# A change to a kernel

A Trainium2 kernel in raw Bass. Each change is traced through the code before it is run; then its result is given, and at the end why.

## The inputs

The reference program's inputs, by name, type and shape:

~~~text
x: float32 [4, 512, 512]
ctx_2048: float32 [4, 1024, 512]
g_xattn: float32 [1]
g_ffn: float32 [1]
L0_xattn_wq: float32 [512, 512]
L0_xattn_bq: float32 [512]
L0_xattn_wkv: float32 [1024, 512]
L0_xattn_bkv: float32 [1024]
L0_xattn_wp: float32 [512, 512]
L0_xattn_bp: float32 [512]
L0_ffn_gate_w: float32 [512, 1536]
L0_ffn_up_w: float32 [512, 1536]
L0_ffn_down_w: float32 [1536, 512]
L0_ffn_gate_scale: float32 [1536]
L0_ffn_up_scale: float32 [1536]
L0_ffn_down_scale: float32 [512]
~~~

## The kernel

This version passes the check below. Parts that the changes do not touch are left out, as marked.

~~~python
from contextlib import ExitStack
import numpy as np
import concourse.bass as bass
from concourse import mybir
ALU = mybir.AluOpType
ACT = mybir.ActivationFunctionType
AX = mybir.AxisListType
F32 = mybir.dt.float32
F16 = mybir.dt.float16
BF16 = mybir.dt.bfloat16
U16 = mybir.dt.uint16
P = 128
B, N, C = 4, 512, 512
M = 1024
H, DH = 16, 32
F = 1536
HG = P // DH
G = H // HG
CT, NT, MT, FT = C // P, N // P, M // P, F // P
SCALE = 1.0 / float(np.sqrt(DH))
EPS = 1e-5
ROUND = 1.5 * 2.0 ** 23
CMAX = 60000.0
FREE_RING, HEAD_RING = (0, 1, 2, 3), (0, 4, 5, 1, 2, 3)
O_BANK, DEN_BANK, PAIR = 4, 5, 6
DIFF, DIFF0 = 4, 2
# ... lines 27 to 37 stand in the diff
              + [f"PROJ{t}" for t in range(NT)] + [f"X2T{c}" for c in range(CT)])
CHAIN = (["V0"] + CHAIN_LAST[0:5] + ["V1", "V2", "V3"] + CHAIN_LAST[5:9] + ["V4"] + CHAIN_LAST[9:13]
         + ["V5", "V6", "V7"] + TURNED + CHAIN_LAST[13:])
PARTS = 2 * NT
# ... lines 42 to 49 stand in the diff
SINGLES = len(DIFFS) - _first
UNIT_MIDS0.update({SINGLES + 2: [("W", 0, 0)], SINGLES + 3: [("W", 1, 0)]})
UNIT_STEPS0[1] = UNIT_STEPS0[1] + [("K", 2, 0)]
UNIT_STEPS0[7] = UNIT_STEPS0[7] + [("K", 3, 0)]
UNIT_LIST0 = [s for u in range(G * MT) for s in UNIT_MIDS0.get(u, []) + UNIT_STEPS0[u]]
def slot(n):
    g, i = divmod(n, PARTS)
    turned = [("S", g - 1, 0)] if i == 1 and g else []
    halved = [("K", 0, 0)] if n == 0 else [("K", g + 1, 0)] if i == 1 and g < G - 1 else []
    before = [("R",) + DIFFS[n - 1][1:]] if n else []
    return turned + before + halved + DIFFS[n:n + 1] if n else halved + DIFFS[:1]
DOWN_AT = {"DOWN0": (2, 6, 10), "DOWN1": (2, 6, 10), "DOWN2": (2, 6), "DOWN3": (1, 8)}
DOWN_AT_LATE = {"DOWN0": (1, 4, 7, 10)}
def beside_products(gates, downs):
    places = [f"K{n}" for n in range(2, 8)] + [f"GU{k}" for k in gates] + [n for n in downs for _ in downs[n]]
    assert len(places) == len(DIFFS) + 2
    steps = {}
    for n, name in enumerate(places):
        steps.setdefault(name, []).append(slot(n) if n <= len(DIFFS) else [("S", G - 1, 0)])
# ... lines 69 to 73 left out
def ffn_seq(b):
    seq = []
    for name in GU_SEQ + (DOWN_SEQ[:1] if b == B - 2 else DOWN_SEQ):
        tops = [f"TOP{s[1]}" for part in AHEAD[b].get(name, []) for s in part if s[0] == "S"]
# ... lines 78 to 88 left out
D_BANK = [{n: k % 8 if k < len(CHAIN) else FREE_RING[(k - len(CHAIN)) % 4] for k, n in enumerate(seq)}
          for seq in D_SEQ[:B - 1]]
_banks = (0, 1, 2, 3, 4, 5, 7, 0, 1, 2, 3, 4, 6, 5, 7, 0)
D_BANK.append({n: _banks[k] if k < len(_banks) else (k + 1) % 8 for k, n in enumerate(D_SEQ[B - 1])})
AHEAD_UNITS = ((11, 13, 15, 17, 19) + tuple(range(SINGLES, SINGLES + 8)), (3,) + tuple(range(8, 25)))
AHEAD_EARLY = (2, 2)
STREAM0 = [s for n in A_SEQ0 for part in STEPS0.get(n, []) for s in part] + UNIT_LIST0
assert [s for s in STREAM0 if s[0] == "D"] == DIFFS
STREAM0 = [s for s in STREAM0 if s[0] in "RSW"]
STREAM = [("R",) + s[1:] for s in DIFFS]
# ... lines 99 to 107 left out
assert _frees == B * len(DIFFS)
UNITS = G * MT
P_RING = (2, 3)
ADDED = (tuple(range(MT - 1)),) * G
ADD_HEADS = 2
ADD_PARTS = HG // ADD_HEADS
ADD_UNITS = [g * MT + t for g in range(G) for t in ADDED[g][1:]]
CTX_CHUNK = 128
CHUNKS = M // CTX_CHUNK
CHUNKS_BY_GATES = ((1, 2, 4, 5, 7, 8, 10, 11),) * 2
# ... lines 118 to 124 stand in the diff
WP_UNITS, WP_ROWS = (0, 1, 3, 4, 6, 7, 9), (6, 9)
W_VARIANCE = 16
W_ALL = 28
# ... lines 128 to 130 left out
assert W_EARLY + sum(W_UNITS) + W_LATE == W_STEPS
W_AHEAD = {"keys1": 5, "shift0": 8, "queries1": 10, "shift1": 13, "stack2": 15, "shift2": 17, "stack3": 19,
           "shift3": 23, "residual": 30}
W_STACK = {2: (15, 15, 15, 15, 15, 16), 3: (19, 19, 19, 20, 20, 22)}
DOWN_FREE = 6
# ... lines 136 to 150 stand in the diff
def hi_count(b, name):
    return b * len(HI_SEQ) + (HI_SEQ0 if b == 0 else HI_SEQ).index(name) + 1
def by_dve(name):
    return name[:2] not in ("OQ", "GU", "SX", "XT")
# ... lines 155 to 167 left out
def copies_count(b, name):
    return b * X_COPIES + TURNED.index(name) + 1
# ... lines 170 to 173 left out
def added(b, u):
    return b > 0 and u % MT in ADDED[u // MT]
def add_count(b, u, j):
    at = u + 1 if u % MT == 0 else u
# ... lines 178 to 197 left out
class Steps:
    def __init__(self, eng, sem):
        self.eng, self.sem, self.n = eng, sem, 0
    def mark(self, ins):
        ins.then_inc(self.sem, 1)
        self.n += 1
        return self.n
    def wait(self, n):
        self.eng.wait_ge(self.sem, n)
def build(nc, ctxT, x, wq, wkvT, wp, gate_w, up_w, down_w, bqT, bkT, bv, bp, gsT, usT, ds,
          g_x, g_f, out):
    with ExitStack() as ctx:
        def sb(name, shape, dt=F32):
            return ctx.enter_context(nc.sbuf_tensor(name, shape, dt))
        def sem(name):
            return ctx.enter_context(nc.semaphore(name))
        ps = ctx.enter_context(nc.psum_tensor("ps", [P, 8, 512], F32))
# ... lines 215 to 237 left out
        sw_q = sb("sw_q", [P, CT])
        sw_p = sb("sw_p", [P, CT])
        small = sb("small", [P, 64])
# ... lines 241 to 256 left out
        xs = sb("xs", [P, NT, C])
        xq = sb("xq", [P, NT, C], BF16)
# ... lines 259 to 274 left out
        x2T = xs[:, :, :].rearrange("p t n -> p (t n)").bitcast(F16).rearrange("p (s c n) -> p s c n", s=2, c=CT)
        tmp = qst[:, 1, :, :].rearrange("p j n -> p (j n)").bitcast(F32).rearrange("p (s n) -> p s n", s=2)
        fus = xq[:, :, :].rearrange("p t n -> p (t n)").bitcast(F32).rearrange("p (s n) -> p s n", s=2)
# ... lines 278 to 281 left out
        bv_rows = r1[0:DH + 1, 3, 0:C // 2].bitcast(F16)
        ones = r1[0:DH + 1, 3, C // 2:C // 2 + P // 2].bitcast(F16)
        sx_bc = r1[:, 0, :]
# ... lines 285 to 289 left out
        xqT = r1[:, 8:10, :].rearrange("p a n -> p (a n)").bitcast(BF16).rearrange("p (c n) -> p c n", c=CT)
# ... lines 291 to 295 left out
        wst = w_up[:, :, :].rearrange("p c f -> p (c f)").bitcast(F32)[:, 0:CT * C].rearrange("p (t c) -> p t c", t=CT)
        wrows = w_down[:, 0:CT, :].bitcast(BF16)
        wdiag = w_down[:, CT:CT + 2, :].rearrange("p a n -> p (a n)").bitcast(F32)
        wkst = vv[:, :, :].rearrange("p (c a) n -> p c (a n)", c=CT)
        cst = r1[:, 0:8, :].rearrange("p (c a) n -> p c (a n)", c=CT)
# ... lines 301 to 308 stand in the diff
            sem("pool_setup"), sem("dve_setup"), sem("act_setup"), sem("pe_setup"), sem("split_hi"), sem("pre_step"))
        w_loaded = [sem("w_loaded0"), sem("w_loaded1"), sem("w_loaded2"), sem("w_loaded3")]
        rows_set = sem("rows_set")
        bv_set, v_out = sem("bv_set"), sem("v_out")
        w_mask, w_magnitude, w_done, w_step = sem("w_mask"), sem("w_magnitude"), sem("w_done"), sem("w_step")
        ctx_in = [sem("ctx_in0"), sem("ctx_in1"), sem("ctx_in2")]
        ctx_hi_done, ctx_ready = sem("ctx_hi_done"), sem("ctx_ready")
        xs_in, xn_ready, x_in, x_biased, stored, x_done = (
            sem("xs_in"), sem("xn_ready"), sem("x_in"), sem("x_biased"), sem("stored"), sem("x_done"))
        a_full, a_free, a_hi, qt_ready = sem("a_full"), sem("a_free"), sem("a_hi"), sem("qt_ready")
        dve_step, var_ready, rstd_ready = sem("dve_step"), sem("var_ready"), sem("rstd_ready")
        xq_ready, diag_ready, oy_ready, oq_ready, oqt_copied, x2_ready = (
            sem("xq_ready"), sem("diag_ready"), sem("oy_ready"), sem("oq_ready"), sem("oqt_copied"), sem("x2_ready"))
        stack_in = [sem("stack_in0"), sem("stack_in1")]
        m_full, m_free, crow_ready = sem("m_full"), sem("m_free"), sem("crow_ready")
        kdiff_ready, diff_full, diff_kept = sem("kdiff_ready"), sem("diff_full"), sem("diff_kept")
        s_full, exp_done, p_used = sem("s_full"), sem("exp_done"), sem("p_used")
        p_dve, acc_read = sem("p_dve"), sem("acc_read")
        o_full, o_out, den_out = sem("o_full"), sem("o_out"), sem("den_out")
        d_full, d_free, x2_hi, silu_done, fu_ready, f_hi, f_ready = (
            sem("d_full"), sem("d_free"), sem("x2_hi"), sem("silu_done"), sem("fu_ready"),
            sem("f_hi"), sem("f_ready"))
        def bank(n, rows=P, dt=F32):
            v = ps[0:rows, n, :]
            return v if dt == F32 else v.bitcast(dt)
        def kept(b, n):
            return kept0[n % 2] if b == 0 else kept1[:, 2 * (n % 2):2 * (n % 2) + 2, :]
        def f2_at(b, part, i):
            if b < B - 2:
                return f2[:, part, i, :]
            k, n = divmod(part * FT + i, 2 * CT)
# ... lines 340 to 345 stand in the diff
            return x_last[:, t, :] if b == B - 1 else xres[:, t, :]
        def crow_rows(g):
            return crow[g // 2 * DH:g // 2 * DH + HG, g % 2, :]
# ... lines 349 to 355 left out
        def down_steps(tiles):
            rows = down_w.rearrange("(c p) f -> p c f", p=P)
            for c in tiles:
# ... lines 359 to 364 left out
        assert len(w_steps) == W_STEPS
        block = ctx.enter_context(nc.Block())
        @block.sync
# ... lines 368 to 380 stand in the diff
                             (bv_bc[:, :], bv.partition_broadcast(P)), (bp_bc[:, :], bp.partition_broadcast(P)),
                             (ds_bc[:, :], ds.partition_broadcast(P))):
                sp.dma_start(dst, src).then_inc(consts_in, 16)
# ... lines 384 to 396 left out
            sp.wait_ge(rows_ready, CT)
            sp.dma_start(wst, wp.rearrange("(t p) c -> p t c", p=P)).then_inc(wp_in, 16)
            def stack(dst_of, sources, g, upto=(0, 0, 0)):
                for dst4, src in enumerate(sources):
# ... lines 401 to 421 left out
            def load_x(b):
                sp.dma_start(xs[:, :, :], x[b].rearrange("(t p) c -> p t c", p=P)).then_inc(xs_in, 16)
# ... lines 424 to 426 left out
            sp.wait_ge(a_free, a_free_count("K1"))
            stack(kst, (khi, khi, klo), 0)
            sp.wait_ge(a_free, a_free_count("Q0"))
            stack(qst, (qhi, qlo, qhi), 0)
            load_weights(W_AHEAD["keys1"])
            sp.wait_ge(a_free, a_free_count("K3"))
# ... lines 433 to 437 left out
            sp.wait_ge(a_free, a_free_count("Q1"))
# ... lines 439 to 441 left out
            for b in range(B):
                for g in range(2, G):
                    if b == 0:
                        load_weights(W_AHEAD[f"stack{g}"])
                    sp.wait_ge(s_full, exp_count(b, (g - 1) * MT - 1, HG - 1))
# ... lines 447 to 457 left out
                if b < B - 1:
                    sp.wait_ge(d_free, d_free_count(b, "Q0"))
# ... lines 460 to 488 left out
        def _(pool):
            nc.gpsimd.memset(identf[:, :], 0.0).then_inc(pool_setup, 1)
            nc.gpsimd.memset(esel[:, :, :], 0.0).then_inc(pool_setup, 1)
            nc.gpsimd.memset(zero[:, :], 0.0).then_inc(pool_setup, 1)
            pool.wait_ge(pool_setup, 1)
            nc.gpsimd.affine_select(out=identf[:, :], in_=identf[:, :], compare_op=ALU.not_equal, fill=1.0,
                                    base=0, pattern=[[-1, P]], channel_multiplier=1).then_inc(pool_setup, 1)
            nc.gpsimd.memset(onesf[:, :], 1.0).then_inc(pool_setup, 1)
            nc.gpsimd.memset(mhalf[:, :], -0.5).then_inc(pool_setup, 1)
            pool.wait_ge(pool_setup, 4)
            nc.gpsimd.tensor_copy(identb[:, :], identf[:, :]).then_inc(pool_setup, 1)
# ... lines 500 to 504 left out
            def split_ctx(b, c):
# ... lines 506 to 508 left out
                cols = slice(c * CTX_CHUNK, (c + 1) * CTX_CHUNK)
# ... lines 510 to 516 left out
            def inverse_deviation(n, tiles=slice(0, NT)):
                pool.wait_ge(var_ready, n)
                nc.gpsimd.tensor_tensor(rstd[:, tiles], mv[:, tiles, 1], mhalf[:, tiles], ALU.pow).then_inc(rstd_ready, 1)
            nc.gpsimd.memset(minus[:, :], -1.0).then_inc(rows_set, 1)
            pool.wait_ge(pool_setup, 7)
            for g in range(G):
                nc.gpsimd.memset(esel[:, g, g:g + 1], 1.0).then_inc(rows_set, 1)
            def round_weights(k):
                w, mag = w_in[W_BUFFER[k]], w_mag[W_BUFFER[k]]
                pool.wait_ge(w_magnitude, k + 1)
                nc.gpsimd.tensor_tensor(w, w, mag, ALU.add).then_inc(w_step, 1)
# ... lines 528 to 539 stand in the diff
            nc.gpsimd.memset(bv_rows[:, :], 0.0).then_inc(bv_set, 1)
            pool.wait_ge(consts_in, 5 * 16)
            for n, row in enumerate((0, DH)):
                pool.wait_ge(bv_set, 2 + n)
                nc.gpsimd.tensor_tensor(bv_rows[row:row + 1, :], bv_bc[row:row + 1, :],
                                        zero[row:row + 1, 0:1].broadcast_to([1, C]), ALU.add).then_inc(bv_set, 1)
# ... lines 546 to 557 left out
            def first_units():
                for k in range(W_STEPS - W_LATE):
                    if k == W_EARLY:
                        pool.wait_ge(a_full, a_count(f"V{MT - 1}"))
                        load_ctx(1, 0)
                    if k == w_at["up", 0, 0]:
                        pool.wait_ge(rows_ready, 2 * CT)
# ... lines 565 to 575 left out
            for b in range(B):
# ... lines 577 to 585 left out
                else:
                    for h in range(2):
                        inverse_deviation(variance_of_x2(b) + h, slice(2 * h, 2 * h + 2))
                if b == 0:
                    for k in range(W_STEPS - W_LATE + W_CHAIN, W_STEPS):
# ... lines 591 to 604 left out
                for c in range(len(CHUNKS_BY_GATES[b]) if ahead else CHUNKS, CHUNKS):
                    chunk(b + 2, c)
        @block.scalar
        def _(act):
# ... lines 609 to 619 stand in the diff
                for t in tiles:
                    act.wait_ge(dve_setup, base + 6 + 2 * (t + 1))
                    nc.scalar.activation(wrows[:, t, :], wst[:, t, :], ACT.Copy, bias=-ROUND).then_inc(rows_ready, 1)
            def x_turned(full, count_of, bank_of):
                act.wait_ge(full, count_of("SX"))
                nc.scalar.copy(sx_bc, bank(bank_of("SX"))).then_inc(x_copied, 1)
                for c in range(CT):
                    act.wait_ge(full, count_of(f"XT{c}"))
                    nc.scalar.copy(xqT[:, c, :], bank(bank_of(f"XT{c}"), dt=BF16)[:, 0:N]).then_inc(x_copied, 1)
            def q_half(n, ct):
                act.wait_ge(qt_ready, n * CT + ct + 1)
                nc.scalar.activation(qhi[:, ct, :], qt[:, ct % 2, :], ACT.Identity,
                                     bias=bq_c[:, ct:ct + 1]).then_inc(a_hi, 1)
            def k_half(full, count, bank_no, n):
                ct, half = divmod(n, 2)
                act.wait_ge(full, count)
                nc.scalar.activation(khi[:, ct, half * 512:(half + 1) * 512], bank(bank_no),
                                     ACT.Identity, bias=bk_c[:, ct:ct + 1]).then_inc(a_hi, 1)
            def first_k_halves(names):
# ... lines 639 to 650 stand in the diff
                    "p (c n) -> p c n", c=2)).then_inc(wq_turned, 1)
# ... lines 652 to 659 stand in the diff
                for s in steps:
                    if s[0] != "D":
                        continue
                    n, first_bank = DIFFS.index(s), diff_bank(b, s)
                    act.wait_ge(diff_full, diff_count(b, s))
                    if n >= 2:
                        act.wait_ge(m_free, FREE_AFTER[b, ("R",) + DIFFS[n - 2][1:]])
                    nc.scalar.activation(kept(b, n), ps[:, first_bank:first_bank + 2, :], ACT.Relu,
                                         scale=2.0).then_inc(diff_kept, 1)
            for c in range(CT):
                if c == CT - 1:
# ... lines 671 to 677 stand in the diff
                    act.wait_ge(a_full, a_count(name))
                    nc.scalar.copy(vv[:, int(name[1:]), :], bank(A_BANK[name])).then_inc(v_out, 1)
            def projection_weights(u):
                if u in WP_ROWS:
                    half = WP_ROWS.index(u)
                    integer_rows(DVE_WP, range(2 * half, 2 * half + 2))
                if ("W", 0, 0) in UNIT_MIDS0.get(u, []):
                    act.wait_ge(consts_in, 5 * 16)
                    act.wait_ge(act_setup, 1)
                    nc.scalar.activation(bp_bc[:, :], bp_bc[:, :], ACT.Copy, scale=tg_c[:, 0:1]).then_inc(act_setup, 1)
                    nc.scalar.activation(ds_bc[:, :], ds_bc[:, :], ACT.Copy, scale=tg_c[:, 1:2]).then_inc(act_setup, 1)
                    act.wait_ge(pe_setup, 2)
                    for half in range(2):
                        nc.scalar.copy(wpT[:, 2 * half:2 * half + 2, :], bank(PAIR + half, dt=BF16).rearrange(
                            "p (c n) -> p c n", c=2)).then_inc(act_setup, 1)
                if ("W", 1, 0) in UNIT_MIDS0.get(u, []):
                    act.wait_ge(pe_setup, 3)
                    nc.scalar.activation(swp_bc[:, :], bank(PAIR), ACT.Copy,
                                         scale=tg_c[:, 0:1]).then_inc(act_setup, 1)
            act.wait_ge(pool_setup, 3)
            for b in range(B):
                nc.scalar.activation(table[:, :], zero[:, :], ACT.Exp)
                for u in range(UNITS):
                    g, t = divmod(u, MT)
# ... lines 702 to 705 left out
                    for j in range(0, HG, heads):
# ... lines 707 to 712 left out
                        nc.scalar.activation(prob[:, s:s + heads, :], ps[:, first_bank:first_bank + heads, :], ACT.Exp,
                                             scale=SCALE).then_inc(exp_done, 1)
                    if t == 0 and g > 0:
                        act.wait_ge(o_full, b * G + g)
                        nc.scalar.copy(oT[:, g - 1, :], bank(O_BANK)).then_inc(o_out, 1)
# ... lines 718 to 720 left out
                nc.scalar.copy(denT, bank(DEN_BANK)).then_inc(den_out, 1)
                nc.scalar.copy(oT[:, G - 1, :], bank(O_BANK)).then_inc(o_out, 1)
                nc.scalar.activation(table[:, :], zero[:, :], ACT.Silu)
                if b < B - 1:
                    for t in range(NT):
                        act.wait_ge(xr_ready, (b + 1) * NT + t + 1)
                        nc.scalar.activation(xq[:, t, :], xs[:, t, :], ACT.Copy, bias=-ROUND).then_inc(xq_ready, 1)
                    act.wait_ge(ctx_ready, (b + 1) * CHUNKS)
                    for t in range(NT):
                        nc.scalar.activation(diag[:, t * P:(t + 1) * P], identf[:, :], ACT.Copy,
                                             scale=sx_in[:, t:t + 1]).then_inc(diag_ready, 1)
                def rounded_outputs(tiles):
                    for t in tiles:
                        act.wait_ge(oy_ready, b * NT + t + 1)
                        nc.scalar.activation(oq[:, t, :], onrm[:, t, :], ACT.Copy, bias=-ROUND).then_inc(oq_ready, 1)
# ... lines 736 to 742 left out
                if b < B - 1:
                    rounded_outputs(range(NT))
                    for c in range(CT):
                        act.wait_ge(d_full, d_full_count(b, f"OQT{c}"))
                        nc.scalar.copy(oqT[:, c, :], bank(d_bank(b, f"OQT{c}"), dt=BF16)[:, 0:N]).then_inc(oqt_copied, 1)
                    x_turned(d_full, lambda name: d_full_count(b, name), lambda name: d_bank(b, name))
                    for c in range(CT):
                        act.wait_ge(d_full, d_full_count(b, f"X2T{c}"))
                        nc.scalar.copy(x2T[:, 0, c, :], bank(d_bank(b, f"X2T{c}"))).then_inc(x2_hi, 1)
# ... lines 752 to 767 left out
                def f_split(i):
                    if i == 0 and b < B - 1:
                        act.wait_ge(d_free, d_free_count(b, f"Q{CT - 1}"))
                    tile, cols = gated(b, i)
                    act.wait_ge(fu_ready, b * FT + i + 1)
                    nc.scalar.copy(f2_at(b, 0, tile)[:, cols], fus[:, i % 2, 0:cols.stop - cols.start]).then_inc(f_hi, 1)
                for i in gates(b):
                    name = f"GU{2 * i}"
                    tile, cols = gated(b, i)
                    width = slice(0, cols.stop - cols.start)
# ... lines 778 to 780 left out
                    nc.scalar.activation(tmp[:, i % 2, width], bank(d_bank(b, name))[:, width], ACT.Silu,
                                         scale=gs_c[:, tile:tile + 1]).then_inc(silu_done, 1)
# ... lines 783 to 792 left out
        def _(dve):
            step = Steps(dve, dve_step)
            setup = [0]
            def chain(ins, wait=True):
                ins.then_inc(dve_setup, 1)
# ... lines 798 to 813 stand in the diff
                    yield
            def scales(src, sx, halves=(range(NT),)):
                for part in halves:
# ... lines 817 to 819 left out
                    yield
# ... lines 821 to 824 left out
            def scaled(src, tiles):
                return [step.mark(nc.vector.tensor_scalar(src[:, t, :], src[:, t, :], rs[:, t:t + 1], 127.0,
                                                          ALU.mult, ALU.min)) for t in tiles]
            def raised(src, tiles, after):
                for t, n in zip(tiles, after):
                    step.wait(n)
                    yield nc.vector.tensor_scalar(src[:, t, :], src[:, t, :], -127.0, ROUND, ALU.max, ALU.add)
            def moments(src, halves=(range(NT),), after=None):
                for part in halves:
# ... lines 834 to 837 left out
                    yield
                step.wait(n)
                nc.vector.memset(small[:, 8:9], 0.0)
# ... lines 841 to 867 left out
            def whole(parts):
                for _ in parts:
                    pass
# ... lines 871 to 874 left out
            def x_ahead(n):
                halves = (range(0, 2), range(2, NT)) if n == 1 else [range(t, t + 1) for t in range(NT)]
                dve.wait_ge(xs_in, (n + 1) * 16)
# ... lines 878 to 880 left out
                for part in halves:
                    for ins in normalised(xs, xs, part):
                        ins.then_inc(xn_ready, 1)
                    yield
                dve.wait_ge(xn_ready, (n + 1) * NT)
# ... lines 886 to 890 left out
                for part in (halves if n == 1 else (range(NT),)):
                    for ins in raised(xs, part, [ends[t] for t in part]):
                        ins.then_inc(xr_ready, 1)
# ... lines 894 to 908 left out
            def q_low(b, n, free):
                dve.wait_ge(a_hi, hi_count(b, f"Q{n}"))
                nc.vector.scalar_tensor_tensor(out=qlo[:, n, :], in0=qt[:, n % 2, :], scalar=bq_c[:, n:n + 1],
                                               in1=qhi[:, n, :], op0=ALU.add, op1=ALU.subtract).then_inc(free, 1)
            def key_difference(b, g):
                dve.wait_ge(a_hi, hi_count(b, f"K{2 * g + 1}"))
                nc.vector.tensor_tensor_reduce(kdiff[:, g % 2, :], khi[:, g, 0:512], khi[:, g, 512:1024], 0.5, -3.0e38,
                                               ALU.subtract, ALU.max, small[:, 9 + g:10 + g]).then_inc(kdiff_ready, 1)
            def maxima(b, steps):
                for s in steps:
# ... lines 919 to 936 left out
                    dve.wait_ge(diff_kept, b * len(DIFFS) + n + 1)
# ... lines 938 to 963 left out
            def ctx_low(c, cols):
                chain(nc.vector.tensor_tensor(ctx_lo[:, c, cols], cst[:, c, cols], ctx_hi[:, c, cols],
                                              ALU.subtract), False)
            for c in range(CT):
                dve.wait_ge(split_hi, 2 * c + 1)
                chain(nc.vector.tensor_tensor(wkv_lo[:, c, 0:C], wkst[:, c, 0:C], wkv_hi[:, c, 0:C], ALU.subtract), False)
                dve.wait_ge(split_hi, 2 * c + 2)
                ctx_low(c, slice(0, 512))
            for c in range(CT):
                dve.wait_ge(split_hi, 2 * CT + c + 1)
                ctx_low(c, slice(512, 1024))
            dve.wait_ge(xs_in, 16)
            whole(moments(xs))
            def first_lows(names):
# ... lines 978 to 1001 stand in the diff
                for t in range(CT):
                    chain(nc.vector.tensor_scalar(wdiag[:, t * P:(t + 1) * P], identf[:, :], sw_p[:, t:t + 1], None,
                                                  ALU.mult), False)
                assert setup[0] == DVE_SETUP, setup[0]
            w_next = [0]
            def w_magnitudes():
                k = w_next[0]
                if k == W_STEPS:
                    return
                w_next[0] += 1
                w, mag = w_in[W_BUFFER[k]], w_mag[W_BUFFER[k]]
                dve.wait_ge(w_loaded[W_BUFFER[k]], 16 * W_COUNT[k])
                if W_BEFORE[k] is not None:
                    dve.wait_ge(w_done, W_BEFORE[k] + 1)
                nc.vector.tensor_scalar(mag.bitcast(U16), w.bitcast(U16).rearrange("p (n h) -> p n h", h=2)[:, :, 1],
                                        0x7F80, None, ALU.bitwise_and).then_inc(w_mask, 1)
                dve.wait_ge(w_mask, k + 1)
                nc.vector.tensor_scalar(mag, mag, 2.0 ** -6, 1.5 * 2.0 ** 20, ALU.max, ALU.mult).then_inc(w_magnitude, 1)
            def v_tile(full, count, bank_no, free, mt):
                dve.wait_ge(full, count)
                nc.vector.tensor_tensor(vv[:, mt, :], bank(bank_no), bv_bc[:, :], ALU.add).then_inc(free, 1)
            def down_tile(b, t, at, name):
                dve.wait_ge(d_full, d_full_count(at, name))
                if t >= 2:
                    dve.wait_ge(x_done, b * NT + t - 1)
                nc.vector.tensor_tensor(down[:, t % 2, :], bank(d_bank(at, name)), ds_bc[:, :],
                                        ALU.mult).then_inc(d_free, 1)
# ... lines 1029 to 1037 stand in the diff
                if n >= 2:
# ... lines 1039 to 1054 stand in the diff
                    ahead = x_ahead(1)
                for u in range(UNITS):
                    g, t = divmod(u, MT)
                    if b == 0:
# ... lines 1059 to 1066 left out
                    for _ in range(W_UNITS[u] if b == 0 else 0):
                        w_magnitudes()
                if not last:
                    assert next(ahead, "end") == "end"
                def next_v(*tiles):
                    for mt in tiles:
                        if not last:
                            v_tile(d_full, d_full_count(b, f"V{mt}"), d_bank(b, f"V{mt}"), d_free, mt)
# ... lines 1075 to 1164 left out
                if not last:
                    dve.wait_ge(x_copied, copies_count(b + 1, "SX"))
                    for n in range(CT):
                        name = f"Q{n}"
                        dve.wait_ge(d_full, d_full_count(b, name))
                        if n >= 2:
                            dve.wait_ge(d_free, d_free_count(b, f"Q{n - 2}"))
# ... lines 1172 to 1221 left out
        def _(pe):
            def turn(out, blocks, last=None):
                for k, r in enumerate(blocks):
                    ident = identf if r.dtype == F32 else identb
                    mm = nc.tensor.transpose(out[:, k * P:(k + 1) * P], r, ident[:, :])
                if last is not None:
                    mm.then_inc(last, 1)
                return mm
            def turn_weights(first_bank):
                for c in range(CT):
                    out = bank(first_bank + c // 2, dt=BF16)[:, (c % 2) * C:(c % 2 + 1) * C]
                    mm = turn(out, [wrows[:, t, c * P:(c + 1) * P] for t in range(CT)])
# ... lines 1234 to 1240 stand in the diff
                        mm.then_inc(last, 1)
                    elif between and (k + 1) % every == 0:
                        between.pop(0)()
                assert not between
            def v_product(out, mt, last, between=(), bias=()):
                m = slice(mt * P, (mt + 1) * P)
                pair(out, [t for k in range(CT) for t in (
                    (ctx_hi[:, k, m], wkv_hi[:, k, C:2 * C]), (ctx_lo[:, k, m], wkv_hi[:, k, C:2 * C]),
                    (ctx_hi[:, k, m], wkv_lo[:, k, C:2 * C]))] + list(bias), last, between, True)
            def k_product(out, n, full, between=()):
                ct, half = divmod(n, 2)
                o, m = slice(ct * P, (ct + 1) * P), slice(half * 512, (half + 1) * 512)
                terms = [t for k in range(CT) for t in (
                    (wkv_hi[:, k, o], ctx_hi[:, k, m]), (wkv_hi[:, k, o], ctx_lo[:, k, m]),
                    (wkv_lo[:, k, o], ctx_hi[:, k, m]))]
                pair(out, terms, full, between)
            def q_product(out, n, full):
                pair(out, [(wqT[:, k, n * P:(n + 1) * P], xqT[:, k, :]) for k in range(CT)], full)
# ... lines 1259 to 1263 left out
            def turn_x(out_bank, n, full):
                turn(bank(out_bank, dt=BF16), [xq[:, t, n * P:(n + 1) * P] for t in range(NT)], full)
            def difference(b, s):
                _, g, i = s
                n, first_bank = DIFFS.index(s), diff_bank(b, s)
                if i == 0:
                    pe.wait_ge(a_hi, hi_count(b, f"Q{g}"))
                    pe.wait_ge(kdiff_ready, b * G + g + 1)
                if n == 0 and b == 0:
                    pe.wait_ge(a_free, max(a_free_count(name) for name in A_BANK if name[0] in "KVQ"
                                           and not by_act(name) and A_BANK[name] in (DIFF, DIFF + 1)))
                elif n == 0:
                    pe.wait_ge(x_copied, copies_count(b, f"XT{CT - 1}"))
# ... lines 1277 to 1279 left out
                else:
                    pe.wait_ge(v_out, v_out_count(f"V{MT - 1}"))
# ... lines 1282 to 1291 left out
            def released(b, before):
# ... lines 1293 to 1296 left out
                elif before in TURNED:
                    pe.wait_ge(x_copied, copies_count(b + 1, before))
# ... lines 1299 to 1304 left out
            def maxima(b, s):
# ... lines 1306 to 1311 left out
                if kind == "S" and b > 0:
                    name = f"TOP{g}"
                    bank_free(b - 1, name)
                    pe.wait_ge(m_free, FREE_AFTER[b, ("R", g, PARTS - 1)])
                    turn_maxima(bank(d_bank(b - 1, name), HG), g, d_full)
# ... lines 1317 to 1323 stand in the diff
                    pe.wait_ge(act_setup, 5 + before[1][1])
                else:
                    pe.wait_ge(m_free, FREE_AFTER[before])
                if kind == "W" and g == 0:
                    pe.wait_ge(rows_ready, 2 * CT)
                    turn_weights(PAIR)
                    return
                if kind == "W":
                    pe.wait_ge(dve_setup, DVE_SETUP)
# ... lines 1333 to 1337 left out
                if kind == "S":
# ... lines 1339 to 1341 left out
                for k in range(2):
                    j = 2 * (i % 2) + k
                    rows = slice(j * DH, (j + 1) * DH)
# ... lines 1345 to 1347 left out
            def scores(b, u, j):
                g, t = divmod(u, MT)
# ... lines 1350 to 1353 left out
                if single(b, u):
                    if u == 0 and j < 2:
                        pe.wait_ge(v_out, max(v_out_count(n) for n in A_BANK if by_act(n) and A_BANK[n] == first_bank))
# ... lines 1357 to 1360 left out
                elif b == 0 and first_bank == DIFF0:
                    pe.wait_ge(diff_kept, len(DIFFS))
# ... lines 1363 to 1373 left out
            def values(b, u):
                g, t = divmod(u, MT)
                if u == 0 and b == 0:
                    pe.wait_ge(v_out, v_out_count(f"V{MT - 1}"))
                    pe.wait_ge(m_free, FREE_AFTER[0, ("R",) + DIFFS[_first - 1][1:]])
                if u == 0:
                    pe.wait_ge(diff_kept, sum(diff_bank(b, s) == DIFF for s in DIFFS) + b * len(DIFFS))
# ... lines 1381 to 1405 left out
            def totals(b, g):
                pe.wait_ge(p_dve, add_count(b, g * MT + ADDED[g][-1], HG - 1))
# ... lines 1408 to 1412 left out
            def a_wait(name):
                same = [n for n in A_SEQ0[:A_SEQ0.index(name)] if A_BANK[n] == A_BANK[name]]
                if same and same[-1] in TURNED:
                    pe.wait_ge(x_copied, copies_count(0, same[-1]))
                elif same and by_act(same[-1]):
                    pe.wait_ge(v_out, v_out_count(same[-1]))
                elif same:
                    pe.wait_ge(a_free, a_free_count(same[-1]))
            for c in range(CT):
                pe.wait_ge(split_hi, 2 * c + 2)
                for part, (wk, ctx_part) in enumerate(((wkv_hi, ctx_hi), (wkv_lo, ctx_hi), (wkv_hi, ctx_lo))):
                    if part > 0:
                        pe.wait_ge(dve_setup, 2 * c + part)
                    for name in K_SEQ0[:CT]:
                        o = slice(int(name[1:]) // 2 * P, (int(name[1:]) // 2 + 1) * P)
                        first, final = c == 0 and part == 0, c == CT - 1 and part == 2
                        mm = nc.tensor.matmul(bank(A_BANK[name]), wk[:, c, o], ctx_part[:, c, 0:512],
                                              start=first, stop=final)
                        if final:
                            mm.then_inc(a_full, 1)
            for k, name in enumerate(K_SEQ0):
                if k < CT:
                    continue
                if k == CT:
# ... lines 1437 to 1446 stand in the diff
                if by_act(name):
                    pe.wait_ge(bv_set, 5)
# ... lines 1449 to 1473 stand in the diff
            for b in range(B):
                last = b == B - 1
                for u in range(UNITS):
                    g, t = divmod(u, MT)
# ... lines 1478 to 1496 left out
                for name in d_seq(b):
# ... lines 1498 to 1557 left out
                    elif kind == "Q":
                        if n == 0:
                            pe.wait_ge(x_copied, (b + 2) * X_COPIES)
# ... lines 1561 to 1628 left out
~~~

## The check

Each version is built for the chip and then run in the instruction-level simulator with its race detector on. The run must end, and the outputs must be finite and agree with the reference within bounds. A version can fail by a data race, a semaphore race, a deadlock, NaN or inf, wrong values, a read of memory that it has not written, or a refusal by the build. The simulator fills memory that was never written with NaN and refuses most reads of bytes that still belong to an earlier tile.

## Change 1, to the kernel above

~~~diff
--- before.py
+++ after.py
@@ -27,11 +27,11 @@
 SCORES = ((0, 2), (0, 6, 2))
 K_SEQ0 = [f"K{n}" for n in (0, 2, 4, 6, 1, 3, 5, 7)]
 TURNED = ["SX"] + [f"XT{c}" for c in range(CT)]
-EARLY_V = ["V0", "V1"]
-A_SEQ0 = (K_SEQ0 + EARLY_V + TURNED + [f"Q{c}" for c in range(CT)]
-          + [f"V{m}" for m in range(len(EARLY_V), MT)])
-A_BANK = {n: HEAD_RING[k % 6] for k, n in enumerate(A_SEQ0[:-MT + len(EARLY_V)])}
-A_BANK.update({f"V{m}": FREE_RING[(m - 1) % 4] for m in range(len(EARLY_V), MT)})
+A_SEQ0 = K_SEQ0 + TURNED + [f"Q{c}" for c in range(CT)] + [f"V{m}" for m in range(MT)]
+A_BANK = {n: HEAD_RING[k % 6] for k, n in enumerate(K_SEQ0)}
+A_BANK.update(SX=5, XT0=6, XT1=6, XT2=7, XT3=7, Q0=6, Q1=7, Q2=1, Q3=2)
+A_BANK.update({f"V{m}": FREE_RING[(m - 1) % 4] for m in range(MT)})
+CHUNKS0 = (slice(0, 1), slice(1, 2), slice(2, CT))
 HI_SEQ = [f"Q{c}" for c in range(CT)] + [f"K{n}" for n in range(8)]
 HI_SEQ0 = [n for n in A_SEQ0 if n[0] in "QK"]
 CHAIN_LAST = (["DEN"] + [f"O{t}" for t in range(NT)] + [f"OQT{c}" for c in range(CT)]
@@ -42,8 +42,8 @@
 DIFFS = [("D", g, i) for g in range(G) for i in range(PARTS)]
 def rest(n):
     return [("R",) + DIFFS[n][1:]] + DIFFS[n + 1:n + 2]
-STEPS0 = {"Q3": [DIFFS[:1]], "V2": [rest(0), rest(1)], "V3": [rest(2), rest(3)], "V4": [rest(4), rest(5)],
-          "V5": [rest(6), rest(7)], "V6": [[("S", 0, 0)], rest(8)], "V7": [rest(9), []]}
+STEPS0 = {"Q3": [DIFFS[:1]], "V0": [rest(0)], "V1": [rest(1), rest(2)], "V2": [rest(3)], "V3": [rest(4), rest(5)],
+          "V4": [rest(6)], "V5": [rest(7)], "V6": [[("S", 0, 0)], rest(8)], "V7": [rest(9), []]}
 _first = 10
 UNIT_STEPS0 = {u: rest(_first + u) if _first + u < len(DIFFS) else [] for u in range(G * MT)}
 UNIT_MIDS0 = {PARTS * g - _first: [("S", g - 1, 0)] for g in range(2, G + 1)}
@@ -118,7 +118,7 @@
 CHUNK_BUFFERS = (None, 1, 2, 2)
 WCH = 512
 W_STEPS = 3 * (C * F // P // WCH)
-W_EARLY, W_LATE = MT - len(EARLY_V), 6
+W_EARLY, W_LATE = 6, 6
 W_CHAIN = 2
 W_NONE = (3, 6, 9, 11, 13, 15, 17, 19)
 W_UNITS = tuple(int(u not in W_NONE) for u in range(UNITS))
@@ -136,15 +136,15 @@
 STACK_DMAS = 6 * HG + 1
 X_COPIES = 1 + CT
 DVE_LOW = CT + 2 * CT
-DVE_WQ = DVE_LOW + 14
+DVE_WQ = DVE_LOW + 6
 DVE_WP = DVE_WQ
 DVE_SETUP = DVE_WP + 18
 def a_count(name):
     return A_SEQ0.index(name) + 1
 def by_act(name):
-    return name[0] == "V" and name not in EARLY_V
+    return name[0] == "V"
 def v_out_count(name):
-    return int(name[1:]) - len(EARLY_V) + 1
+    return int(name[1:]) + 1
 def a_free_count(name):
     assert not by_act(name)
     return sum(n[0] not in "SX" and not by_act(n) for n in A_SEQ0[:A_SEQ0.index(name) + 1])
@@ -301,8 +301,9 @@
         gates_in = sem("gates_in")
         biases_in, minus_in, wq_turned = sem("biases_in"), sem("minus_in"), sem("wq_turned")
         consts_in, wq_in, wp_in, wv_in = sem("consts_in"), sem("wq_in"), sem("wp_in"), sem("wv_in")
-        wk_in = [sem("wk_in0"), sem("wk_in1"), sem("wk_in2"), sem("wk_in3")]
-        c0_in = [sem("c0_in0"), sem("c0_in1"), sem("c0_in2"), sem("c0_in3"), sem("c0_in4")]
+        wk_in = [sem("wk_in0"), sem("wk_in1"), sem("wk_in2")]
+        c0_in = [sem("c0_in0"), sem("c0_in1"), sem("c0_in2"), sem("c0_in3")]
+        wq_raised, wq_clipped = sem("wq_raised"), sem("wq_clipped")
         rows_ready, wv_low, xr_ready, x_copied = (
             sem("rows_ready"), sem("wv_low"), sem("xr_ready"), sem("x_copied"))
         pool_setup, dve_setup, act_setup, pe_setup, split_hi, pre_step = (
@@ -340,6 +341,8 @@
             return (ctx_hi, ctx_lo, wkv_hi)[k][:, n // 2, n % 2 * N:(n % 2 + 1) * N]
         def gated(b, i):
             return (i, slice(0, N)) if b < B - 1 else (i % FT, slice(i // FT * HALF, (i // FT + 1) * HALF))
+        def turned_half(c):
+            return bank(A_BANK[f"XT{c}"], dt=BF16)[:, c % 2 * N:(c % 2 + 1) * N]
         def gates(b):
             return range(FT if b < B - 1 else 2 * FT)
         def residual(b, t):
@@ -368,13 +371,13 @@
         def _(sp):
             wkv_rows = wkvT.rearrange("(c p) o -> p c o", p=P)
             ctx_rows = ctxT[0].rearrange("(c p) m -> p c m", p=P)
-            for c in range(CT):
-                sp.dma_start(wkst[:, c, 0:C], wkv_rows[:, c, 0:C]).then_inc(wk_in[c], 16)
-                sp.dma_start(cst[:, c, 0:512], ctx_rows[:, c, 0:512]).then_inc(c0_in[c], 16)
-            sp.dma_start(cst[:, :, 512:1024], ctx_rows[:, :, 512:1024]).then_inc(c0_in[CT], 16)
+            for k, chunks in enumerate(CHUNKS0):
+                sp.dma_start(wkst[:, chunks, 0:C], wkv_rows[:, chunks, 0:C]).then_inc(wk_in[k], 16)
+                sp.dma_start(cst[:, chunks, 0:512], ctx_rows[:, chunks, 0:512]).then_inc(c0_in[k], 16)
+            sp.dma_start(cst[:, :, 512:1024], ctx_rows[:, :, 512:1024]).then_inc(c0_in[len(CHUNKS0)], 16)
+            sp.dma_start(xs[:, :, :], x[0].rearrange("(t p) c -> p t c", p=P)).then_inc(xs_in, 16)
             sp.dma_start(bk_c[:, :], bkT).then_inc(biases_in, 16)
             sp.dma_start(bq_c[:, :], bqT).then_inc(biases_in, 16)
-            sp.dma_start(xs[:, :, :], x[0].rearrange("(t p) c -> p t c", p=P)).then_inc(xs_in, 16)
             sp.dma_start(wst, wq.rearrange("(t p) c -> p t c", p=P)).then_inc(wq_in, 16)
             sp.dma_start(wkst[:, :, C:2 * C], wkv_rows[:, :, C:2 * C]).then_inc(wv_in, 16)
             for dst, src in ((gs_c[:, :], gsT), (us_c[:, :], usT),
@@ -528,12 +531,11 @@
                 pool.wait_ge(w_step, k + 1)
                 nc.gpsimd.tensor_tensor(w_steps[k][1], w, mag, ALU.subtract).then_inc(w_done, 1)
             inverse_deviation(1)
-            pool.wait_ge(xn_ready, NT)
+            pool.wait_ge(xr_ready, NT)
             for c in range(CT):
                 pool.wait_ge(split_hi, 3 * CT + c + 1)
                 nc.gpsimd.tensor_tensor(wkv_lo[:, c, C:2 * C], wkst[:, c, C:2 * C], wkv_hi[:, c, C:2 * C],
                                         ALU.subtract).then_inc(wv_low, 1)
-            pool.wait_ge(xr_ready, NT)
             pool.wait_ge(dve_setup, DVE_LOW)
             pool.wait_ge(split_hi, 3 * CT)
             nc.gpsimd.memset(ones[:, :], 1.0).then_inc(bv_set, 1)
@@ -609,11 +611,11 @@
             act.wait_ge(pool_setup, 3)
             nc.scalar.activation(table[:, :], zero[:, :], ACT.Tanh)
             for c in range(CT):
-                act.wait_ge(wk_in[c], 16)
+                act.wait_ge(wk_in[min(c, 2)], 16)
                 nc.scalar.copy(wkv_hi[:, c, 0:C], wkst[:, c, 0:C]).then_inc(split_hi, 1)
-                act.wait_ge(c0_in[c], 16)
+                act.wait_ge(c0_in[min(c, 2)], 16)
                 nc.scalar.copy(ctx_hi[:, c, 0:512], cst[:, c, 0:512]).then_inc(split_hi, 1)
-            act.wait_ge(c0_in[CT], 16)
+            act.wait_ge(c0_in[len(CHUNKS0)], 16)
             for c in range(CT):
                 nc.scalar.copy(ctx_hi[:, c, 512:1024], cst[:, c, 512:1024]).then_inc(split_hi, 1)
             def integer_rows(base, tiles=range(CT)):
@@ -639,12 +641,17 @@
                 for name in names:
                     k_half(a_full, a_count(name), A_BANK[name], int(name[1:]))
             act.wait_ge(biases_in, 2 * 16)
-            first_k_halves(K_SEQ0[:4])
+            first_k_halves(K_SEQ0[:6])
+            act.wait_ge(dve_setup, DVE_WQ)
+            for t in range(CT):
+                nc.scalar.activation(wst[:, t, :], wst[:, t, :], ACT.Copy, bias=ROUND,
+                                     scale=small[:, CT + t:CT + t + 1]).then_inc(wq_raised, 1)
+            for t in range(CT):
+                act.wait_ge(wq_raised, t + 1)
+                nc.scalar.activation(wrows[:, t, :], wst[:, t, :], ACT.Copy, bias=-ROUND).then_inc(rows_ready, 1)
             act.wait_ge(wv_in, 16)
             for c in range(CT):
                 nc.scalar.copy(wkv_hi[:, c, C:2 * C], wkst[:, c, C:2 * C]).then_inc(split_hi, 1)
-            integer_rows(DVE_LOW)
-            first_k_halves(K_SEQ0[4:6])
             act.wait_ge(pe_setup, 1)
             for half in range(2):
                 nc.scalar.copy(wqT[:, 2 * half:2 * half + 2, :], bank(6 + half, dt=BF16).rearrange(
@@ -652,8 +659,13 @@
             for t in range(NT):
                 act.wait_ge(xr_ready, t + 1)
                 nc.scalar.activation(xq[:, t, :], xs[:, t, :], ACT.Copy, bias=-ROUND).then_inc(xq_ready, 1)
-            first_k_halves(K_SEQ0[6:8])
-            x_turned(a_full, a_count, lambda name: A_BANK[name])
+            first_k_halves(K_SEQ0[6:7])
+            act.wait_ge(a_full, a_count("SX"))
+            nc.scalar.copy(sx_bc, bank(A_BANK["SX"])).then_inc(x_copied, 1)
+            for c in range(CT):
+                act.wait_ge(a_full, a_count(f"XT{c | 1}"))
+                nc.scalar.copy(xqT[:, c, :], turned_half(c)).then_inc(x_copied, 1)
+            first_k_halves(K_SEQ0[7:8])
             act.wait_ge(gates_in, 2 * 16)
             nc.scalar.activation(tg_c[:, :], g_c[:, :], ACT.Tanh).then_inc(act_setup, 1)
             def differences(b, steps):
@@ -671,7 +683,7 @@
                     for part in STEPS0[f"Q{c}"]:
                         differences(0, part)
                 q_half(0, c)
-            for name in A_SEQ0[-MT + len(EARLY_V):]:
+            for name in A_SEQ0[-MT:]:
                 for part in STEPS0.get(name, []):
                     differences(0, part)
                 if by_act(name):
@@ -798,16 +810,17 @@
                 setup[0] += 1
                 if wait:
                     dve.wait_ge(dve_setup, setup[0])
-            def quantise_weight(dst_scale):
-                tiles = range(CT)
-                for t in tiles:
+            def weight_scales(dst_scale):
+                for t in range(CT):
                     chain(nc.vector.tensor_reduce(small[:, t:t + 1], wst[:, t, :], AX.X, ALU.max,
                                                   apply_absolute_value=True), t == CT - 1)
                     if t % 2:
                         yield
                 chain(nc.vector.tensor_scalar(dst_scale[:, :], small[:, 0:CT], 1.0 / 127.0, 1e-8, ALU.mult, ALU.max))
                 chain(nc.vector.reciprocal(small[:, CT:2 * CT], dst_scale[:, :]))
-                for t in tiles:
+            def quantise_weight(dst_scale):
+                yield from weight_scales(dst_scale)
+                for t in range(CT):
                     w = wst[:, t, :]
                     chain(nc.vector.tensor_scalar(w, w, small[:, CT + t:CT + t + 1], 127.0, ALU.mult, ALU.min))
                     chain(nc.vector.tensor_scalar(w, w, -127.0, ROUND, ALU.max, ALU.add), False)
@@ -978,24 +991,24 @@
                 for name in names:
                     k_low(0, int(name[1:]), A_BANK[name], a_free)
             dve.wait_ge(biases_in, 2 * 16)
+            dve.wait_ge(wq_in, 16)
+            whole(weight_scales(sw_q))
+            assert setup[0] == DVE_WQ, setup[0]
             first_lows(K_SEQ0[:2])
-            dve.wait_ge(wq_in, 16)
-            whole(quantise_weight(sw_q))
-            assert setup[0] == DVE_WQ, setup[0]
             dve.wait_ge(rstd_ready, 1)
             for ins in normalised(xs, xs):
                 ins.then_inc(xn_ready, 1)
             dve.wait_ge(xn_ready, NT)
             first_scales = scales(xs, sx_in)
-            first_lows(K_SEQ0[2:3])
             next(first_scales)
-            first_lows(K_SEQ0[3:5])
+            dve.wait_ge(rows_ready, CT)
+            nc.vector.tensor_scalar(wrows[:, :, :], wrows[:, :, :], 127.0, -127.0, ALU.min, ALU.max).then_inc(wq_clipped, 1)
             whole(first_scales)
             for ins in raised(xs, range(NT), scaled(xs, range(NT))):
                 ins.then_inc(xr_ready, 1)
             dve.wait_ge(pool_setup, 7)
             scale_diagonals()
-            first_lows(K_SEQ0[5:])
+            first_lows(K_SEQ0[2:7])
             def projection_weights():
                 dve.wait_ge(wp_in, 16)
                 yield from quantise_weight(sw_p)
@@ -1029,9 +1042,6 @@
                 dve.wait_ge(d_free, d_free_count(at, name))
                 nc.vector.tensor_tensor(residual(b, t), residual(b, t), down[:, t % 2, :], ALU.add).then_inc(x_done, 1)
             wp_parts = projection_weights()
-            dve.wait_ge(consts_in, 5 * 16)
-            for n in range(len(EARLY_V)):
-                v_tile(a_full, a_count(f"V{n}"), A_BANK[f"V{n}"], a_free, n)
             key_difference(0, 0)
             dve.wait_ge(x_copied, 1)
             for n in range(CT):
@@ -1039,16 +1049,19 @@
                     dve.wait_ge(a_free, a_free_count(f"Q{n - 2}"))
                 dve.wait_ge(a_full, a_count(f"Q{n}"))
                 q_scaled(n, bank(A_BANK[f"Q{n}"]))
+                if n == 1:
+                    first_lows(K_SEQ0[7:])
                 if 1 <= n < CT - 1:
                     q_low(0, n - 1, a_free)
-            for n in range(len(EARLY_V), MT):
-                if n == len(EARLY_V) + 1:
+            for n in range(MT):
+                if n == 3:
                     key_difference(0, 1)
                 for k, part in enumerate(STEPS0.get(f"V{n}", [])):
                     maxima(0, part)
-                    if n == len(EARLY_V):
-                        q_low(0, CT - 2 + k, a_free)
-                w_magnitudes()
+                    if n < 2 and k == 0:
+                        q_low(0, CT - 2 + n, a_free)
+                if n >= MT - W_EARLY:
+                    w_magnitudes()
             for b in range(B):
                 last = b == B - 1
                 if b == 0:
@@ -1234,7 +1247,7 @@
                 mm.then_inc(pe_setup, 1)
             def pair(out, terms, last, between=(), behind=False):
                 between = list(between)
-                every = len(terms) // (len(between) + (0 if between and behind else 1))
+                every = len(terms) // (max(len(between), 2) if between and behind else len(between) + 1)
                 for k, (l, r) in enumerate(terms):
                     mm = nc.tensor.matmul(out, l, r, start=(k == 0), stop=(k == len(terms) - 1))
                     if k == len(terms) - 1:
@@ -1317,7 +1330,7 @@
                     return
                 before = PREVIOUS[b, s]
                 if before is None:
-                    pe.wait_ge(wq_turned, 2)
+                    pe.wait_ge(a_free, a_free_count("Q1"))
                 elif before[1][0] == "S":
                     pe.wait_ge(crow_ready, before[0] * G + before[1][1] + 1)
                 elif before[1][0] == "W":
@@ -1437,10 +1450,9 @@
                     pe.wait_ge(dve_setup, 3 * CT)
                 a_wait(name)
                 k_product(bank(A_BANK[name]), int(name[1:]), a_full)
-                if k == 5:
-                    pe.wait_ge(pool_setup, 7)
-                    pe.wait_ge(rows_ready, CT)
-                    turn_weights(6)
+            pe.wait_ge(pool_setup, 7)
+            pe.wait_ge(wq_clipped, 1)
+            turn_weights(6)
             def first_v(n):
                 name = f"V{n}"
                 a_wait(name)
@@ -1449,25 +1461,22 @@
                 v_product(bank(A_BANK[name]), n, a_full, [lambda part=part: [maxima(0, s) for s in part]
                                                           for part in STEPS0.get(name, [])],
                           [(ones[:, :], bv_rows[:, :])] if by_act(name) else ())
-            pe.wait_ge(wv_low, CT)
-            for n in range(len(EARLY_V)):
-                first_v(n)
             pe.wait_ge(diag_ready, NT)
             a_wait("SX")
             scales_product(bank(A_BANK["SX"]), a_full)
             pe.wait_ge(xq_ready, NT)
             for n in range(CT):
-                a_wait(f"XT{n}")
-                turn_x(A_BANK[f"XT{n}"], n, a_full)
+                pe.wait_ge(wq_turned, n // 2 + 1)
+                turn(turned_half(n), [xq[:, t, n * P:(n + 1) * P] for t in range(NT)], a_full)
             pe.wait_ge(x_copied, X_COPIES)
-            pe.wait_ge(wq_turned, 2)
             for n in range(CT):
                 a_wait(f"Q{n}")
                 q_product(bank(A_BANK[f"Q{n}"]), n, a_full)
+            pe.wait_ge(wv_low, CT)
             for part in STEPS0[f"Q{CT - 1}"]:
                 for s in part:
                     maxima(0, s)
-            for n in range(len(EARLY_V), MT):
+            for n in range(MT):
                 first_v(n)
             pe.wait_ge(rows_set, 1 + G)
             pe.wait_ge(minus_in, 16)
~~~

### Trace

1. Hunks in order.
 - Bank tables: `EARLY_V` goes; `A_SEQ0` = 8 K, SX, XT0-3, Q0-3, V0-7; explicit `A_BANK`; new `CHUNKS0`.
 - `STEPS0` is respread over V0..V7.
 - `W_EARLY` is 6 as before; `DVE_WQ = DVE_LOW + 6`; `by_act` is true for every V; `v_out_count` starts at V0.
 - Semaphores: three `wk_in`, four `c0_in`, new `wq_raised`, `wq_clipped`. New `turned_half`.
 - SP loads by chunk, with xs earlier.
 - Pool waits `xr_ready` before the `wv_low` work.
 - ACT: grouped waits, rounding of wq, split K halves, XT copies.
 - DVE: `weight_scales`, a clip of `wrows`, reordered lows, V loop from 0.
 - PE: `every`, the first "R" wait, `turn_weights(6)` after all K, V after Q.

2. Banks. K_SEQ0 = K0,K2,K4,K6,K1,K3,K5,K7 takes HEAD_RING (0,4,5,1,2,3,0,4). So K5 is in bank 0, K7 in 4, K4 in 5, K6 in 1, K1 in 2, K3 in 3. SX is in 5, after K4. Q0 is in 6, Q1 in 7, Q2 in 1 (after K6), Q3 in 2 (after K1). V_m uses FREE_RING[(m-1)%4]: V0→3, V1→0, V2→1, V3→2, V4→3, V5→0, V6→1, V7→2. `a_wait("V0")` finds K3, V1 finds K5, V2 finds Q2, V3 finds Q3, V4 finds V0 by ACT and so waits on `v_out`. Each last user has a release count.

3. Bank 6 and 7 chain. `turn_weights(6)` puts wq transposes in 6 and 7 as BF16, two c per bank. ACT copies bank 6 then 7, `wq_turned` 1 and 2. XT n: `pe.wait_ge(wq_turned, n // 2 + 1)`; XT0 and XT1 wait 1 (bank 6), XT2 and XT3 wait 2. XT1 writes the second half of bank 6 while ACT might read the first half: ACT waits `a_count(f"XT{c | 1}")`, so c=0 waits XT1 and c=2 waits XT3. No two engines share a bank there. Each transpose writes 512 bf16, 1 KiB; two fit 2 KiB. A transpose clears only written bits, not data. Q0 in bank 6: `pe.wait_ge(x_copied, X_COPIES)` = 5 covers all. Closed.

4. Is SX safe in bank 5? `a_wait("SX")` waits `a_free_count("K4")`. The count sums names not in "SX" by first letter ("XT" and "SX" excluded) and not V; K4 is 3. DVE `k_low` increments in K_SEQ0 order, so 3 means K4's low part is done. DVE issues `first_lows(K_SEQ0[2:7])` before that. The increments are K0..K5 (7), then the later K7.

5. The `a_free` order must match A_SEQ0: 8 K, then Q0..Q3. Now K7's low comes after `q_scaled(1)`. Inside the loop: n=0: q_scaled(0). n=1: q_scaled(1), `first_lows(K_SEQ0[7:])` → a_free 8, then `q_low(0, 0)` → 9. n=2: `wait a_free a_free_count("Q0")` = 9, met. q_scaled(2), q_low(1) → 10. n=3: wait Q1 = 10, q_scaled(3). Then q_low 2 and 3 in the V loop → 11, 12. Order consistent.

6. Does K7's delay deadlock? PE's K products are at k = 4..7; `a_wait("K5")` needs K0's release (1), `a_wait("K7")` needs K2's (2). DVE issues these as `first_lows(K_SEQ0[:2])` after the weight scales, which need wq loaded. ACT does six K halves first, K0..K3, then waits `dve_setup` DVE_WQ. ACT's first six need `a_full` 1..6, with K1 and K3 in banks 2 and 3, fresh. DVE then runs first_lows needing a_hi 1 and 2. PE completes K5 and K7. No cycle.
 After K, PE waits `wq_clipped`. DVE reaches the clip after `next(first_scales)`, waiting `rows_ready` 4. ACT raises `rows_ready` after `dve_setup` DVE_WQ, so it depends on neither PE nor K7. ACT then does wkv_hi V and waits `pe_setup` 1: PE after the clip. Fine.
 ACT `xr_ready` comes from DVE before its lows of `K_SEQ0[2:7]`. ACT `first_k_halves(K_SEQ0[6:7])` is K5, with a_full 7. PE SX needs `diag_ready` (scale_diagonals, unseen engine part for DVE) and a_free 3; DVE waits on a_hi up to 7, K5, which ACT supplies before SX. Closed.
 ACT then waits SX, XT1, XT3, copies, then `K_SEQ0[7:8]`: K7, then Q highs. DVE's `dve.wait_ge(x_copied, 1)` is met. q_scaled(0) needs Q0 product, q_scaled(1) Q1; then K7's low needs a_hi of K7, issued before q_half(0). Good.

7. Does `a_hi` order agree with `HI_SEQ0`? That is A_SEQ0's K and Q: K's then Q0..Q3. ACT issues K first six, K5, K7, then q_half. Consistent.
 `key_difference(0, 0)` waits `hi_count(0,"K1")` = 5: met early.

8. DVE_WQ count. `weight_scales`: four reduces, one tensor_scalar, one reciprocal = 6. DVE_LOW = 4 + 8 = 12; assert 18 = 12 + 6 holds. DVE_WP = 18; projection weights add 6 + 8 + 4 = 18 = DVE_SETUP − DVE_WP. `integer_rows(DVE_WP, …)` waits base + 6 + 2(t+1), matching. The reduce chain waits at t = 3 only.
 Are the reduces' increments met by the ctx waits? PE waits 3*CT = 12 = lows complete in DVE order, printed as counted earlier. Fine.

9. The rounding on ACT. `wst*scale + ROUND` uses one FMA, and the result is written in place as F32; `small[:, CT + t:...]` reads the reciprocal waited by DVE_WQ. The bias is a float ROUND with Copy, as in `bias=-ROUND`, also a float. Scale as a pointer AP with Copy is already used in the printed `scale=sx_in[:, t:t + 1]`. Then −ROUND, integers to bf16, and DVE clips to ±127 after. Clip after rounding versus before: |w·r| ≤ 127 roughly, so results agree. With magnitude up to 127 exact in bf16, no loss.
 Does DVE overwrite `small[:, CT:2*CT]` before ACT reads? `quantise_weight(sw_p)` runs later, after `wp_in`, and SP waits `rows_ready` CT. `moments` writes `small[:, 8:9]`, outside 4..7; `scales` body is left out. Reduces into small 0..3 are read only by DVE. Closed as far as printed.

10. The clip of `wrows` is in place by DVE, `[P, 4, 512]` bf16, after `rows_ready` 4. PE reads after `wq_clipped`. The next writer of `wrows`, ACT's `integer_rows(DVE_WP)`, runs at unit 6, after `pe_setup` 1 was waited. `rows_ready` also frees `wst`: SP loads wp there, and ACT has read wst by then. DVE's reduces are ahead through dve_setup. Closed.

11. Aliases. `wrows` sits in w_down and `wst` in w_up; xqT is r1[8:10], cst r1[0:8], `sx_bc` r1[0], bv_rows r1[3]. ACT writes sx_bc after cst's readers: ctx_low is before normalising on DVE, and PE's SX needs `diag_ready`, which comes after. Pool's `bv_rows` waits `dve_setup` DVE_LOW and split_hi 12. split_hi order: 8, then 4 → 12, then V copies 13..16. Unmoved in order.
 Pool's wait on `xr_ready` moved ahead, then `xn_ready` is no longer waited by Pool; xr implies it.

12. V values: `vv` aliases `wkst`. ACT's V copies write `vv[:, mt]` over wkst. Readers of wkst: ACT splits, DVE wkv_lo, Pool `wv_low`. PE waits `wv_low` CT before V, and a V product's a_full orders ACT after. The bias now comes from `bv_rows`, waited by `bv_set` 5. In the old form V0 and V1 were on DVE with bv_bc; now ones and bv_rows add the row. ones and bv_rows have DH + 1 rows, rows 0 and 32 filled, as V2..V7 did. The term is stopped as the last. Equal.
 Does Pool reach bv_set? It waits `consts_in` only after wv_low; PE's V waits it; no reverse dependence.

13. `differences` and steps. Steps: Q3 D0; V0 rest(0) = R0, D1; V1 rest(1), rest(2); V2 rest(3); V3 4,5; V4 6; V5 7; V6 S, 8; V7 9, []. Diffs order and index 10 as `_first` match.
 `pair` with bias has 13 terms. One part: max(1,2)=2, every = 6, fires after k=5, and between becomes empty. Two parts: every = 6, at k=5 and k=11, both before the last k=12. With the bias, 13 is given for all V in `first_v`. If a product had 12 terms and two parts, the second at k=11 would be the last, which takes the `if k == len-1` branch. That branch's middle is left out, and for 12 terms the former every was 12//2 = 6 too, so the two-part form is the same; only one part changes.

14. DVE loop: n=0: maxima(part0 = R0,D1), k==0 → q_low(2). n=1: part 0 → q_low(3) after rest(1). PE V2 waits a_free of Q2 = 11, V3 waits Q3 = 12. PE rest(0) and rest(1) lie in V0 and V1, before. W magnitudes: n ≥ 2 gives 6 calls; W_EARLY = 6.
 PE's `D` waits: D0 waits `a_hi` Q0, kdiff, and max `a_free` over K, V, Q in banks 4 and 5: K2, K4, K7 → 8. K7's low occurs in DVE's n=1, before. x_copied for SX's bank 5: PE has waited 5. D1 in V0 uses banks 2 and 3 or 4? DIFF0 = 2 for odd diffs is possible; bank 3 holds V0 and 2 holds Q3 then. `diff_bank` is left out.

15. The D1 question: `elif b == 0 and first_bank == DIFF0: pe.wait_ge(diff_kept, len(DIFFS))` shows DIFF0's pair 2,3 serves differences in batch 0 — yet V_m's use FREE_RING 0..3. The passing code also placed V2..V7 in banks 1,2,3,0 beside differences, and `else: pe.wait_ge(v_out, v_out_count(f"V{MT - 1}"))` makes the DIFF0 pair wait for V7, so during V the pair is 4,5. Where the turned maxima sit: PAIR = 6. Closed as far as printed.

16. First R at bank 6 or 7: `before is None` now waits `a_free_count("Q1")` = 10. Q0 and Q1 sit in banks 6 and 7. DVE's q_scaled reads the bank; q_low increments a_free: q_low(0) → 9, q_low(1) → 10, both after q_scaled. DVE reaches 10 at n=2, which needs Q2, issued ahead. No deadlock.
 Does q_low wait on ACT q_half(1)? ACT performs `differences(D0)` around Q3's q_half; D0 by PE needs only a_hi Q0. Fine.

17. `scores` wait: `v_out_count(n) for n in A_BANK if by_act(n) and A_BANK[n] == first_bank` still finds V's for bank 0 or 1. The users of `v_out` totals, `difference` and `values`, use V7 = 8, which is ACT's total. 8 copies for batch 0: `A_SEQ0[-MT:]`.
 DVE's `v_tile(a_full…)` removal took `consts_in` 80 with it. Later DVE reads of ds_bc, bv_bc in `v_tile(d_full…)`: bv_bc is loaded by DMA at `consts_in`. Does DVE still learn of it? PE's V products waited `bv_set` 5, which Pool issued after consts_in 80, and DVE later waits on products downstream; ds_bc passes through act_setup too. gs_c and bp likewise. Transitive order holds through semaphores.

18. `wk_in[min(c, 2)]`: c=2,3 both wait chunk slice(2,4). PE's `biases_in` unaffected: queue order xs earlier only. `xs_in` 16 once. Semaphore count: minus 2 plus 2.

19. Weighing. Every bank handover, `a_free`, `a_hi`, and `dve_setup` count agrees, and no cycle appears. The riskiest new access is XT sharing banks 6 and 7 in halves; `a_count(f"XT{c | 1}")` and `wq_turned` close it. Left-out `scales` and `diff_bank` carry the remaining doubt. The forecast is a pass.

Verdict before the run: it passes the check (chance of passing: 77 in 100).

### Result

The version passed the check.

## Why change 1 passed

A near version failed with a data race:

~~~text
PsumBankConflict: PSUM bank conflict (core 0): Activation READ(ps) and the earlier PE WRITE(ps) both use PSUM bank 6, partitions 0-31, and nothing orders them: the earlier instruction is PE instruction #124 and engine Activation is only synchronized with PE instructions through #120.
Prior Instruction I-5473 :  PE Matmult out=[dt.bfloat16@ps_set+7040:[[8192, 128], [1, 128]]] in=[dt.bfloat16@identb_set:[[128, 128], [1, 128]], dt.bfloat16@xq_set+1664:[[2048, 128], [1, 128]]] start_tensor_calc=True stop_tensor_calc=True is_transpose=True tile_size=(128, 128) tile_position=(0, 0)  update:S[a_full]++1
[cut]
~~~

From that version to this one:

~~~diff
--- before.py
+++ after.py
@@ -664,5 +664,5 @@
             nc.scalar.copy(sx_bc, bank(A_BANK["SX"])).then_inc(x_copied, 1)
             for c in range(CT):
-                act.wait_ge(a_full, a_count(f"XT{c}"))
+                act.wait_ge(a_full, a_count(f"XT{c | 1}"))
                 nc.scalar.copy(xqT[:, c, :], turned_half(c)).then_inc(x_copied, 1)
             first_k_halves(K_SEQ0[7:8])
~~~

The likeliest place to break is the new packing of two transposed chunks into one PSUM bank: `turned_half` puts XT0 and XT1 in the halves of bank 6, and XT2 and XT3 in those of bank 7. PE can still be writing one half when ACT copies the other. The skill page on PSUM forbids two engines in one bank × quadrant at once, even at disjoint columns.

The line that keeps it right is `act.wait_ge(a_full, a_count(f"XT{c | 1}"))`: c = 0 and 1 wait for XT1, c = 2 and 3 for XT3. No copy starts before its bank's last transpose completes.

The near version waited for `XT{c}`. Its message names the pair's PE side: offset 7040 is 6144 (bank 6) + 512 + 384, and `xq_set+1664` is 3·512 + 128, so this is XT1's fourth transpose, PE instruction #124. Activation was synchronised only through #120, four earlier, which is XT0's last transpose. The message does not print the ACT instruction; it is likely the copy for c = 0.

The opposite direction is closed by `pe.wait_ge(wq_turned, n // 2 + 1)` before the transposes and `pe.wait_ge(x_copied, X_COPIES)` before Q0 and Q1 reuse the banks. The near version on a chip: not run.

The trace in hindsight. The forecast was right. Step 3 decided it: it asked whether XT1 is written while ACT reads XT0, and closed it with `XT{c | 1}`, the very line the near version lacks.

Step 13 is false where it says "That branch's middle is left out": the hunk and the listing join, and the branch holds only `mm.then_inc(last, 1)`, followed later by `assert not between`. A second part due at k = 11 of 12 terms would therefore trip that assert.

Step 6 is false where it says that ACT's `rows_ready` depends on neither PE nor K7. In ACT's order it follows `first_k_halves(K_SEQ0[:6])`, which waits for PE's first six K products; these come before PE's wait on `wq_clipped`, so there is still no cycle. Step 16 is false where it says that D0 by PE needs only a_hi Q0: `difference` also waits for `kdiff_ready` and, as step 14 says, for `a_free` 8. Step 18 gives `biases_in` to PE, but the printed waits on it are those of ACT and DVE.

Steps 6, 9, 14 and 15 rested on left-out lines: the bodies of `scales` and `scale_diagonals`, and `diff_bank`. The pass settles those doubts for the simulator's check only.

To carry over. When a change packs two PE outputs into one PSUM bank, check that the reader on another engine waits for the last write to that bank, not just for the half it reads.
